# A change to a kernel

A Trainium2 kernel in raw Bass. Each change is traced through the code before it is run; then its result is given, and at the end why.

## The inputs

From the reference program:

~~~python
kernel_name = 'mk_gnn_ffn_d1_gnn_r8_8cf8da'
~~~

The reference program's inputs, by name, type and shape:

~~~text
x: float32 [12500, 256]
src: int32 [200000]
dst: int32 [200000]
L0_gnn_W0_self: float32 [256, 256]
L0_gnn_W0_neigh: float32 [256, 256]
L0_gnn_b0: float32 [256]
L0_gnn_W1_self: float32 [256, 256]
L0_gnn_W1_neigh: float32 [256, 256]
L0_gnn_b1: float32 [256]
L0_gnn_W2_self: float32 [256, 256]
L0_gnn_W2_neigh: float32 [256, 256]
L0_gnn_b2: float32 [256]
L0_ffn_attention_mask: float32 [8, 1, 1, 512]
L0_ffn_wr: float32 [256, 1]
L0_ffn_br: float32 [1]
L0_ffn_w1: float32 [256, 1024]
L0_ffn_b1: float32 [1024]
L0_ffn_w2: float32 [1024, 256]
L0_ffn_b2: float32 [256]
~~~

## The kernel

This version passes the check below. Parts that the changes do not touch are left out, as marked.

~~~python
from contextlib import ExitStack
import numpy as np
import concourse.bass as bass
from concourse import mybir
ALU = mybir.AluOpType
ACT = mybir.ActivationFunctionType
AX = mybir.AxisListType
F32 = mybir.dt.float32
BF16 = mybir.dt.bfloat16
I32 = mybir.dt.int32
P = 128
PARTS = 3
GROUP = 4
RING = 16
RING_BLOCKS = RING // GROUP
LN_EPS = 1e-5
LAYERS = 3
PEEL = 6
LAST_LOOPED = 96
# ... lines 20 to 29 stand in the diff
COUNT_RING = 4
def gnn_ffn_program(nc, x, src, dst, w_self, w_neigh, b_gnn, wr, br, w1, b1, w2, b2, out):
    N, D = x.shape
    E = src.shape[0]
    H = w1.shape[1]
    KD, KH = D // P, H // P
    NT = -(-N // P)
    TAIL_ROWS = N - (NT - 1) * P
    TILES = -(-E // P)
    TAIL_EDGES = E - (TILES - 1) * P
    BLOCKS = -(-TILES // GROUP)
    TURN_TILES = RING
    HALF_TILES = TURN_TILES // 2
    HALF_BLOCKS = HALF_TILES // GROUP
    PADDED = -(-TILES // TURN_TILES) * TURN_TILES
    PADDED_BLOCKS = PADDED // GROUP
    TURNS_PER_LAYER = PADDED // TURN_TILES
    FULL_TURNS = BLOCKS // RING_BLOCKS
    LAST_BLOCKS = BLOCKS - FULL_TURNS * RING_BLOCKS
    PAIRS = BLOCKS + NT - 1
    CHUNKS = -(-PADDED // P)
    WHOLE = TILES // P
# ... lines 52 to 55 left out
    BATCHES = NT // BATCH + 1
# ... lines 57 to 60 left out
    T0_MAX = FULL_TURNS - 1
    COUNT_GROUPS = DENSE * P // GROUP_NODES
    COUNT_TURNS = COUNT_GROUPS // 8
# ... lines 64 to 80 stand in the diff
    assert LAST_LOOPED % BATCH == 0 and FIN_BATCHES <= 2 * FIN_BUFS
    assert KD == 2 and NT > LAST_LOOPED + 1 and TAIL_EDGES < P and PADDED_BLOCKS > BLOCKS
    def rows(n):
# ... lines 84 to 90 stand in the diff
        def sb(name, shape, dt=F32):
            return ctx.enter_context(nc.sbuf_tensor(name, shape, dt))
        def psum(name, shape):
            return ctx.enter_context(nc.psum_tensor(name, shape, F32))
        def sem(name):
            return ctx.enter_context(nc.semaphore(name))
        resid = sb("resid", [P, NT, D])
# ... lines 98 to 100 left out
        idx_ring = sb("idx_ring", [P, 2, HALF_TILES], I32)
# ... lines 102 to 112 left out
        DENSE_A = COUNT_TURNS * CHUNKS_PER_BLOCK * 32
        DENSE_T = CHUNKS_PER_BLOCK * D
        dense = sb("dense", [P, 2 * (DENSE_A + DENSE_T)])
        counts = [dense[:, p * DENSE_A:(p + 1) * DENSE_A].rearrange("p (n c) -> p n c", c=CHUNKS_PER_BLOCK)
# ... lines 117 to 119 left out
        y32 = [sb(f"y32_{p}", [P, D]) for p in range(2)]
# ... lines 121 to 127 stand in the diff
            return dense[:, used[0] - cols:used[0]]
        stage = build_area(COUNT_COLS * 32).rearrange("p (k n c) -> p k n c", n=32, c=CHUNKS_PER_BLOCK)
# ... lines 130 to 143 left out
        ones = sb("ones", [P, P + 2])
        ones_bf = ones[:].bitcast(BF16)
        xb = [sb(f"xb{p}", [P, D]) for p in range(2)]
        feat = [sb(f"feat{p}", [P, D]) for p in range(2)]
        x1 = [sb(f"x1_{p}", [P, D]) for p in range(2)]
        featT = [sb(f"featT{p}", [P, KD, P]) for p in range(2)]
        split = [sb(f"split{p}", [P, PARTS, D], BF16) for p in range(2)]
# ... lines 151 to 157 stand in the diff
        rstd4 = [sb(f"rstd4_{p}", [P, BATCH]) for p in range(2)]
# ... lines 159 to 166 left out
        deg = sb("deg", [P, 1])
        inv_deg = sb("inv_deg", [P, NT])
# ... lines 169 to 179 left out
        part, trial, gains = (stats4[0][:].rearrange("p b s -> p (b s)")[:, k * TRIALS:(k + 1) * TRIALS]
                              for k in range(3))
# ... lines 182 to 185 left out
        hid = psum("hid", [P, 2, 512])
        y0 = psum("y0", [P, 512])
# ... lines 188 to 195 stand in the diff
        def product_ps(phase, p):
# ... lines 197 to 204 left out
        FREE_WINDOWS = 48
        at = [FREE_WINDOWS * D]
        def scratch(cols, dt=F32):
            a = resid[:].rearrange("p n d -> p (n d)")[:, at[0]:at[0] + cols]
            at[0] += cols
            return a if dt == F32 else a.bitcast(dt)
# ... lines 211 to 213 left out
        before = scratch(BLOCKS)
        edge_i = scratch(2 * CHUNKS * P, I32).rearrange("p (s c e) -> p s c e", s=2, e=P)
        edge_f = scratch(2 * CHUNKS * P).rearrange("p (s c e) -> p s c e", s=2, e=P)
        idx_all = scratch(CHUNKS * P, I32)
# ... lines 218 to 223 stand in the diff
        edges_loaded = sem("edges_loaded")
        last_loaded = sem("last_loaded")
        prep = sem("prep")
# ... lines 227 to 232 left out
        idx_loaded = [sem(f"idx_loaded{h}") for h in range(2)]
        ids_ready = sem("ids_ready")
# ... lines 235 to 239 left out
        groups_ready = sem("groups_ready")
# ... lines 241 to 243 left out
        count_copied = sem("count_copied")
        counts_stored = sem("counts_stored")
# ... lines 246 to 251 stand in the diff
        rows_ready = sem("rows_ready")
        slots_free = sem("slots_free")
        pool_turn = sem("pool_turn")
        dve_turn = sem("dve_turn")
        act_turn = sem("act_turn")
        onehot_ready = sem("onehot_ready")
        agg_ready = sem("agg_ready")
# ... lines 259 to 265 left out
        ln_ready = sem("ln_ready")
# ... lines 267 to 272 left out
        lo_added = sem("lo_added")
        lo_copied = sem("lo_copied")
        mid_added = sem("mid_added")
        slots_stored = [sem(f"slots_stored{k}") for k in range(4)]
        mean_ready = sem("mean_ready")
        ln_copied = sem("ln_copied")
        z_tp_ready = sem("z_tp_ready")
# ... lines 280 to 286 left out
        deg_ready = sem("deg_ready")
        inv_ready = sem("inv_ready")
# ... lines 289 to 331 left out
        def over_windows(eng, depth, loops, slot):
            at_slot = 0
            for part, (begin, end, unroll) in enumerate(loops):
                for w in range(at_slot, begin):
                    slot(w, w // 2, w % 2, None)
                with eng.Fori(0, (end - begin) // unroll) as i:
                    for j in range(unroll):
                        slot(i * unroll + (begin + j), i * (unroll // 2) + (begin + j) // 2, (begin + j) % 2,
                             (part, i, j))
                at_slot = end
# ... lines 342 to 359 stand in the diff
            return list(zip([first] + cuts, cuts + [end]))
# ... lines 361 to 368 stand in the diff
            return half - (delay - p + 1) // 2
        def col(n):
            return bass.ds(n, 1) if not isinstance(n, int) else slice(n, n + 1)
# ... lines 372 to 378 stand in the diff
            found = []
# ... lines 380 to 434 left out
        def _(sp):
# ... lines 436 to 478 left out
            with sp.Fori(1, FREE_WINDOWS // (4 * BATCH)) as turn:
                for q in range(4):
# ... lines 481 to 496 stand in the diff
                                turns = FULL_TURNS + (q < LAST_BLOCKS)
# ... lines 498 to 515 stand in the diff
                if k == FIN_AFTER_FFN:
# ... lines 517 to 528 left out
        def _(pool):
# ... lines 530 to 536 left out
            g.iota(group_base, [[GROUP_NODES * COUNT_COLS, COUNT_GROUPS]], base=0, channel_multiplier=0, **small
                   ).then_inc(consts, 1)
# ... lines 539 to 544 stand in the diff
                        pool.wait_ge(stored[p], 16 * (NT // 2) * layer)
                else:
                    for k in range(4):
                        pool.wait_ge(slots_stored[k], 16 * (1 + BATCHES // 4 + (k < 2)))
                def gather_turn(it, blocks):
                    for h in range(2):
                        pool.wait_ge(idx_loaded[h], it * 16 + idx_base)
                        for q in range(h * HALF_BLOCKS, min((h + 1) * HALF_BLOCKS, blocks)):
                            pool.wait_ge(slots_free, it * RING_BLOCKS + q + free_base)
                            pool.sem_inc(pool_turn, 1)
                            for j in range(q * GROUP, (q + 1) * GROUP):
                                i = j - h * HALF_TILES
                                g.indirect_dma_start(gath[:, j, 0:PARTS * D], None, table[layer][:, :],
                                                     bass.IndirectOffsetOnAxis(ap=idx_ring[:, h, i:i + 1], axis=0)
                                                     ).then_inc(landed[q], 16)
                idx_base, free_base = 16, 1
# ... lines 561 to 569 stand in the diff
            pe.sem_inc(slots_free, RING_BLOCKS)
            pe.sem_inc(count_used, COUNT_RING)
            pe.wait_ge(consts, N_CONSTS)
            pe.wait_ge(ident_ready, 1)
            pe.wait_ge(prep, 3)
# ... lines 575 to 629 left out
            def count_ends():
                pe.wait_ge(src_split, 1)
                sums = (TILES - 1 + 511) // 512
                for c in range(sums):
# ... lines 634 to 636 left out
                    mm(count_ps[:, 0:cols], ident[:, P - 1:P].to_broadcast([P, P]), dst_f[:, c * 512:c * 512 + cols],
# ... lines 638 to 643 stand in the diff
                def count_tile(t, stop):
                    slot = pe.snap((t + g) % COUNT_RING)
# ... lines 646 to 664 left out
                def first_half():
                    opened()
# ... lines 667 to 712 stand in the diff
                if layer == 2 and (not isinstance(n, int) or n >= 2):
# ... lines 714 to 730 left out
                def block_products(b, last_block=False):
# ... lines 732 to 735 left out
                    for j in range(GROUP):
# ... lines 737 to 741 left out
                        last = mm(low, oh, tile_rows[:, :, 2 * D:2 * D + lo_cols], start=False, **flags)
                    return last
                for k, (begin, end) in enumerate(sub_spans(pe, first, shared, parts)):
                    if 0 < k <= len(between):
                        between[k - 1]()
                    with pe.If(begin < end):
                        with pe.Fori(begin, end) as b:
# ... lines 749 to 755 stand in the diff
            pe_t0, pe_left = first_block(pe)
            pe_base = [(1, 1)] + [[pe.snap(pe_left * (RING_BLOCKS * layer) + (layer * (blocks - RING_BLOCKS * FULL_TURNS) + 1))
                                   for blocks in (PAIRS - DENSE, PADDED_BLOCKS)] for layer in range(1, LAYERS)]
            pe_groups = group_bounds(pe)
            def slot_layer0(w, half, p, part):
# ... lines 761 to 768 left out
                if isinstance(w, int) and w == COUNT_AT - 2:
                    pieces = [count_ends]
                elif slot is not None:
                    halved = isinstance(w, int) and w == COUNT_AT
                    steps = [count_group(g, b, halved) for g, b in
# ... lines 774 to 779 stand in the diff
            pe.wait_ge(w2g_loaded, 32)
            def slot_layer1(w, half, p, part):
                if exists(w - 3):
                    layer_product(2, w - 3, 1 - p)
# ... lines 784 to 790 stand in the diff
                    next(rows_step, None)
                    if exists(w):
# ... lines 793 to 814 left out
            def slot_ffn(w, half, p, part):
# ... lines 816 to 818 left out
                if exists(w - 2):
                    transposes(3, w - 2, p)
# ... lines 821 to 827 stand in the diff
                    next(rows_step, None)
                    if exists(w):
# ... lines 830 to 859 left out
        def _(dve):
# ... lines 861 to 944 left out
            def copy_chunk(c, at_c, cols):
                dve.wait_ge(edge_T, c * 2 + 1)
                v.tensor_copy(idx_all[:, bass.ds(at_c, cols)], yb[0][:, 0:cols]).then_inc(edge_T_copied, 1)
                dve.wait_ge(edge_T, c * 2 + 2)
                v.tensor_copy(dst_f[:, bass.ds(at_c, cols)], yb[1][:, 0:cols]).then_inc(edge_T_copied, 1)
            with dve.Fori(0, CHUNKS - 1) as c:
                copy_chunk(c, dve.snap(c * P), P)
            copy_chunk(CHUNKS - 1, (CHUNKS - 1) * P, PADDED - (CHUNKS - 1) * P)
# ... lines 953 to 979 stand in the diff
            dve.wait_ge(pad_ready, 1)
            over_batches(dve, slot_phase0, PREP_TURN, BATCHES)
            dve.wait_ge(w_loaded, N_WEIGHTS)
            dve.wait_ge(lo4_ready, BATCHES)
            def x_stats(phase, n, half, p, src_tile):
                v.bn_stats(stats[p][0:rows(n), :], src_tile).then_inc(stats_ready, 1)
# ... lines 986 to 997 left out
            def split_product(phase, n, p, part):
# ... lines 999 to 1006 left out
                v.tensor_tensor(resid[0:r, col(w), :], y[0:r, D:2 * D], bias[0:r, phase - 1, :],
                                ALU.add).then_inc(self_ready, 1)
                dve.wait_ge(mid_ready, upto(phase, n))
                v.tensor_tensor(split[p][0:r, 2, :], rest[0:r, :], split[p][0:r, 1, :],
                                ALU.subtract).then_inc(lo_ready, 1)
            dve_blocks = pair_blocks(dve)
            def onehots(layer, n, half, p, part, between=()):
                w = window_of(layer, n, part)
# ... lines 1015 to 1022 stand in the diff
                    dve.wait_ge(ids_ready, w + ((NT - DENSE) * layer + 1))
# ... lines 1024 to 1030 stand in the diff
                        v.tensor_tensor(onehot[:, bass.ds(pair, GROUP), :],
                                        ids.unsqueeze(1).to_broadcast([P, GROUP, P]),
                                        dst_f[:, bass.ds(tiles, GROUP)].unsqueeze(2).to_broadcast([P, GROUP, P]),
                                        ALU.is_equal).then_inc(onehot_ready, 1)
                        return
                    dve.sem_inc(dve_turn, 1)
# ... lines 1037 to 1040 left out
                    last.then_inc(onehot_ready, 1)
                spans = sub_spans(dve, first, shared, len(between) + 1)
                for (begin, end), other_work in zip(spans, between):
                    with dve.If(begin < end):
                        with dve.Fori(begin, end) as b:
                            block_onehots(b)
# ... lines 1047 to 1062 stand in the diff
                                       op1=ALU.add).then_inc(mid_added, 1)
                dve.wait_ge(mid_added, n + 1)
                v.scalar_tensor_tensor(out=mean, in0=agg[p][0:r, 0:D], scalar=inv, in1=mean, op0=ALU.mult,
                                       op1=ALU.add).then_inc(mean_ready, 1)
            def aggregate_done(layer, n, p, part):
                r, w = rows(n), window_of(layer, n, part)
                dve.wait_ge(agg_ready, n + (layer * NT + 1))
# ... lines 1070 to 1127 left out
            def count_onehots(g, bounds, halved):
# ... lines 1129 to 1151 left out
                def first_half():
                    dve.wait_ge(count_copied, g + 1)
                    dve.sem_inc(dve_turn, 1)
                    with dve.If(lo < mid):
# ... lines 1156 to 1167 stand in the diff
                    opening, *pieces = [piece for pair in steps for piece in pair]
                    opening()
# ... lines 1170 to 1178 stand in the diff
            def slot_layer1(w, half, p, part):
                if exists(w):
# ... lines 1181 to 1329 left out
        def _(act):
# ... lines 1331 to 1372 left out
            def copy_counts(j):
                def one(g):
                    act.wait_ge(count_ready, g + 1)
                    act.sem_inc(act_turn, 1)
                    a.copy(stage[:, :, j * GROUP_NODES:(j + 1) * GROUP_NODES, :].rearrange("p k n c -> p n k c"),
                           count_ps[:, 0:GROUP_NODES * COUNT_COLS].rearrange(
                               "p (n k c) -> p n k c", n=GROUP_NODES, c=CHUNKS_PER_BLOCK)).then_inc(count_copied, 1)
                return one
            def store_counts(turn):
                act.wait_ge(count_copied, turn * 8 + 10)
# ... lines 1383 to 1397 stand in the diff
                                  ).then_inc(node_rows_loaded[p], 16)
                    act.dma_start(node_rows[p][0:TAIL_ROWS, 1, :], window_rows(rows_f32[layer], NT - 1)
                                  ).then_inc(node_rows_loaded[p], 16)
                else:
                    act.dma_start(node_rows[p], window_span(rows_f32[layer], k * CHUNKS_PER_BLOCK)
# ... lines 1403 to 1413 stand in the diff
                    cols = len(batch_windows(b))
# ... lines 1415 to 1448 left out
            for k in range(4):
# ... lines 1450 to 1465 stand in the diff
                act.wait_ge(z_tp_ready, n + 1)
# ... lines 1467 to 1470 left out
            def relu0(n, p):
# ... lines 1472 to 1475 left out
                for m in range(KD):
                    last = a.activation(featT[p][:, m, 0:r], hT[:, m, 0:r], ACT.Relu, bias=bias0[:, m:m + 1])
# ... lines 1478 to 1488 stand in the diff
                    copy_zT(w - 2, p)
                slot = count_slot(w, part)
                if slot is not None:
                    odd = (w - COUNT_AT) % 2 if isinstance(w, int) else part[2]
# ... lines 1493 to 1498 stand in the diff
                    copy_rest(1, w - 4, p, part)
# ... lines 1500 to 1507 stand in the diff
                act.dma_start(w_gnn2[:, :, h * D:(h + 1) * D],
                              w.rearrange("(k p) n -> p k n", p=P)).then_inc(w2g_loaded, 16)
            act.dma_start(w1_sb, w1.rearrange("(k p) n -> p k n", p=P)).then_inc(w1_loaded, 16)
            act.wait_ge(counts_stored, 16 * (COUNT_TURNS + 1))
# ... lines 1512 to 1567 left out
        return nc.dram_tensor(name, a.shape, mybir.dt.from_np(a.dtype), kind="ExternalInput").ap()
# ... lines 1569 to 1578 left out
~~~

## The check

Each version is built for the chip and then run in the instruction-level simulator with its race detector on. The run must end, and the outputs must be finite and agree with the reference within bounds. A version can fail by a data race, a semaphore race, a deadlock, NaN or inf, wrong values, a read of memory that it has not written, or a refusal by the build. The simulator fills memory that was never written with NaN and refuses most reads of bytes that still belong to an earlier tile.

## Change 1, to the kernel above

~~~diff
--- before.py
+++ after.py
@@ -20,10 +20,11 @@
 BATCH = 4
 FIN_BUFS = 19
 DENSE = 4
+DENSE0 = 2
 CHUNKS_PER_BLOCK = 4
 GROUP_NODES = 4
 COUNT_COLS = 100
-DENSE_AT = 6
+DENSE_AT = (36, 6, 6)
 COUNT_AT = 2
 COUNT_LOOPED = 6
 SLOT_GROUPS = 4
@@ -64,17 +65,20 @@
     COUNT_END = COUNT_AT + COUNT_GROUPS // SLOT_GROUPS
     DENSE_BLOCKS = -(-NT // CHUNKS_PER_BLOCK)
     LOOPED_BLOCKS = DENSE_BLOCKS - 1
-    DENSE_LAST = DENSE_AT + LOOPED_BLOCKS
-    DENSE_WINDOWS = DENSE_LAST + 1
-    REJOINED = DENSE_WINDOWS + 2 * DENSE - 1
-    CLEAN = REJOINED + 4
-    COUNT_LOOPS = [(COUNT_LOOPED, COUNT_END, 2), (COUNT_END, LAST_LOOPED, 2)]
+    dense_nodes = (DENSE0, DENSE, DENSE)
+    DENSE_LAST = [at + LOOPED_BLOCKS for at in DENSE_AT]
+    DENSE_WINDOWS = [at + 1 for at in DENSE_LAST]
+    REJOINED = [at + 2 * k - 1 for at, k in zip(DENSE_WINDOWS, dense_nodes)]
+    CLEAN = [(at + 5) // 2 * 2 for at in REJOINED]
+    COUNT_LOOPS = [(COUNT_LOOPED, COUNT_END, 2), (DENSE_AT[0], DENSE_LAST[0], 2), (CLEAN[0], LAST_LOOPED, 2)]
+    COUNT_LOAD_LOOPS = [(COUNT_LOOPED, COUNT_END, 2), (DENSE_AT[0], DENSE_LAST[0] - 2, 2), (CLEAN[0], LAST_LOOPED, 2)]
     assert SLOT_GROUPS == 4 and (COUNT_LOOPED - COUNT_AT) % 2 == 0 and COUNT_LOOPED % 2 == 0 and COUNT_LOOPED >= 4
     TILE_BITS = TILES.bit_length()
-    DENSE_LOOPS = [(DENSE_AT, DENSE_LAST, 2), (CLEAN, LAST_LOOPED, 2)]
-    LOAD_LOOPS = [(DENSE_AT, DENSE_LAST - 2, 2), (CLEAN, LAST_LOOPED, 2)]
+    DENSE_LOOPS = [(DENSE_AT[1], DENSE_LAST[1], 2), (CLEAN[1], LAST_LOOPED, 2)]
+    LOAD_LOOPS = [(DENSE_AT[1], DENSE_LAST[1] - 2, 2), (CLEAN[1], LAST_LOOPED, 2)]
     assert COUNT_COLS == DENSE_BLOCKS * CHUNKS_PER_BLOCK and GROUP_NODES * COUNT_COLS < 512 and DENSE % 4 == 0
-    assert LOOPED_BLOCKS % 2 == 0 and CLEAN % 2 == 0 and COUNT_END % 2 == 0 and COUNT_END < LAST_LOOPED
+    assert LOOPED_BLOCKS % 2 == 0 and COUNT_END % 2 == 0 and COUNT_END + 2 <= DENSE_AT[0] and CLEAN[0] < LAST_LOOPED
+    assert DENSE0 % 2 == 0 and DENSE0 <= DENSE and DENSE_AT[1:] == (6, 6)
     assert COUNT_GROUPS == P and (NT - 1) % CHUNKS_PER_BLOCK == 1
     assert ROUNDS[0] == FFN_ROUNDS
     FIN_BATCHES = LAST_LOOPED // BATCH
@@ -84,7 +88,7 @@
         return TAIL_ROWS if isinstance(n, int) and n == NT - 1 else P
     table = [nc.dram_tensor(f"table{l}", (N, PARTS * D), BF16).ap() for l in range(LAYERS)]
     idx_dram = nc.dram_tensor("idx_dram", (P, PADDED + TURN_TILES), I32).ap()
-    rows_f32 = [None] + [nc.dram_tensor(f"rows_f32_{l}", (N, D), F32).ap() for l in range(1, LAYERS)]
+    rows_f32 = [nc.dram_tensor(f"rows_f32_{l}", (N, D), F32).ap() for l in range(LAYERS)]
     counts_dram = nc.dram_tensor("counts_dram", (DENSE_BLOCKS, P, COUNT_TURNS, CHUNKS_PER_BLOCK * 32), F32).ap()
     yw_dram = nc.dram_tensor("yw_dram", (N, D), F32).ap()
     with ExitStack() as ctx:
@@ -121,7 +125,7 @@
         group_tiles = sb("group_tiles", [1, COUNT_GROUPS // 2, 2], I32)
         group_pairs = sb("group_pairs", [1, COUNT_GROUPS // 2 + 1], I32)
         lo_sb = [sb(f"lo_sb{p}", [P, D + 1]) for p in range(2)]
-        skipped = sb("skipped", [1, 2], I32)
+        skipped = sb("skipped", [1, 4], I32)
         used = [0]
         def build_area(cols):
             used[0] += cols
@@ -151,7 +155,10 @@
         rest = sb("rest", [P, D])
         hidT = [sb(f"hidT{p}", [P, KH, P]) for p in range(2)]
         w_gnn2 = hidT[0][:].rearrange("p k n -> p (k n)").rearrange("p (k n) -> p k n", k=KD)
-        yw = [sb(f"yw{p}", [P, D]) for p in range(2)]
+        yw_both = sb("yw_both", [P, 2 * D])
+        yw = [yw_both[:, p * D:(p + 1) * D] for p in range(2)]
+        degree_parts = yw_both[:]
+        dense_deg = sb("dense_deg", [P, DENSE0])
         stats4 = [sb(f"stats4_{p}", [P, BATCH, 6]) for p in range(2)]
         mv4 = [sb(f"mv4_{p}", [P, BATCH, 2]) for p in range(2)]
         sd4 = [sb(f"sd4_{p}", [P, BATCH]) for p in range(2)]
@@ -188,8 +195,9 @@
         lo0 = psum("lo0", [P, 512])
         agg_lo = lo0[:]
         count_ps = psum("count_ps", [P, 512])
-        dense_banks = [None, (lo0[:], hid[:, 1, :]), (lo0[:], count_ps[:])]
-        dense_ps = [banks and [t[:, h * D:(h + 1) * D] for t in banks for h in range(2)] for banks in dense_banks]
+        dense_banks = [(count_ps[:],), (lo0[:], hid[:, 1, :]), (lo0[:], count_ps[:])]
+        dense_ps = [[t[:, h * D:(h + 1) * D] for t in banks for h in range(2)] for banks in dense_banks]
+        assert [len(sums) for sums in dense_ps] == list(dense_nodes)
         window_ids = [None if bank is None else [bank[:, p * P:(p + 1) * P] for p in range(2)]
                       for bank in (hid[:, 0, :], count_ps[:], None)]
         yb = [y0[:], hid[:, 0, :]]
@@ -218,6 +226,7 @@
         win_cnt = scratch(1)
         win_block = scratch(NT + 2, I32).rearrange("p (j t) -> p j t", t=2)
         shifted = scratch(NT, I32).rearrange("p (t j) -> p t j", t=2)
+        first_blocks = scratch(1, I32)[0:1, :]
         assert at[0] <= LAST_LOOPED * D
         consts = sem("consts")
         w_loaded = sem("w_loaded")
@@ -246,6 +255,10 @@
         counts_loaded = [sem(f"counts_loaded{p}") for p in range(2)]
         node_rows_loaded = [sem(f"node_rows_loaded{p}") for p in range(2)]
         dense_done = sem("dense_done")
+        rows0_stored = sem("rows0_stored")
+        degrees_summed = sem("degrees_summed")
+        dense_deg_ready = sem("dense_deg_ready")
+        dense_inv_ready = sem("dense_inv_ready")
         y32_stored = [sem(f"y32_stored{p}") for p in range(2)]
         landed = [sem(f"landed{q}") for q in range(RING_BLOCKS)]
         w2g_loaded = sem("w2g_loaded")
@@ -342,18 +355,21 @@
             for w in range(at_slot, NT + depth):
                 slot(w, w // 2, w % 2, None)
         def window_of(layer, n, part):
-            if layer == 0 or not exists(n):
+            k, at = dense_nodes[layer], DENSE_WINDOWS[layer]
+            if not exists(n):
                 return n
             if isinstance(n, int):
-                if n < DENSE_WINDOWS:
-                    return n + DENSE
-                if n < REJOINED:
-                    turn, other = divmod(n - DENSE_WINDOWS, 2)
-                    return DENSE_WINDOWS + DENSE + turn if other else turn
+                if n < at:
+                    return n + k
+                if n < REJOINED[layer]:
+                    turn, other = divmod(n - at, 2)
+                    return at + k + turn if other else turn
                 return n
-            return n + DENSE if part[0] == 0 else n
+            return n + k if part[0] <= dense_loop(layer) else n
+        def dense_loop(layer):
+            return 1 if layer == 0 else 0
         def gathered(layer, w):
-            return layer == 0 or not isinstance(w, int) or w >= DENSE
+            return not isinstance(w, int) or w >= dense_nodes[layer]
         def sub_spans(eng, first, end, parts):
             shift = parts.bit_length() - 1
             cuts = [eng.snap((first * (parts - k) + end * k) >> shift) for k in range(1, parts)]
@@ -361,8 +377,10 @@
         def parity(w, p):
             return w % 2 if isinstance(w, int) else p
         def first_block(eng):
-            return (eng.value_load(skipped[0:1, 0:1], min_val=0, max_val=T0_MAX),
-                    eng.value_load(skipped[0:1, 1:2], min_val=1, max_val=FULL_TURNS))
+            return (eng.value_load(skipped[0:1, 2:3], min_val=0, max_val=T0_MAX),
+                    eng.value_load(skipped[0:1, 3:4], min_val=1, max_val=FULL_TURNS))
+        def first_turn(eng):
+            return eng.value_load(skipped[0:1, 0:1], min_val=0, max_val=T0_MAX)
         def exists(n):
             return not isinstance(n, int) or 0 <= n < NT
         def earlier(half, p, delay):
@@ -372,7 +390,7 @@
         def half_of(layer, half, part, w):
             if isinstance(w, int):
                 return w // 2
-            return half + DENSE // 2 if layer and part[0] == 0 else half
+            return half + dense_nodes[layer] // 2 if part[0] <= dense_loop(layer) else half
         def window_rows(t, n):
             return t[n * P:n * P + rows(n), :] if isinstance(n, int) else t[bass.ds(n * P, P), :]
         def pair_blocks(eng):
@@ -481,16 +499,27 @@
                     load_x(turn, q)
             sp.wait_ge(steps_ready, 1)
             t0, turns_left = first_block(sp)
+            skip0 = first_turn(sp)
+            last_turn = sp.snap(t0 + turns_left, min_val=1, max_val=FULL_TURNS)
+            later_t0 = sp.value_load(skipped[0:1, 1:2], min_val=0, max_val=T0_MAX)
             sp.dma_start(idx_dram[:, 0:PADDED], idx_all[:, 0:PADDED]).then_inc(idx_stored, 16)
-            sp.dma_start(idx_dram[:, PADDED:PADDED + TURN_TILES], idx_all[:, bass.ds(t0 * TURN_TILES, TURN_TILES)]
+            sp.dma_start(idx_dram[:, PADDED:PADDED + TURN_TILES], idx_all[:, bass.ds(later_t0 * TURN_TILES, TURN_TILES)]
                          ).then_inc(idx_stored, 16)
             sp.wait_ge(idx_stored, 32)
             for h in range(2):
-                sp.dma_start(idx_ring[:, h, :], idx_dram[:, h * HALF_TILES:(h + 1) * HALF_TILES]).then_inc(idx_loaded[h], 16)
+                sp.dma_start(idx_ring[:, h, :], idx_dram[:, bass.ds(skip0 * TURN_TILES + h * HALF_TILES, HALF_TILES)]
+                             ).then_inc(idx_loaded[h], 16)
             sp.dma_start(src_low.bitcast(I32), idx_dram[:, 0:PADDED]).then_inc(src_loaded, 16)
             over_batches(sp, load_x, FREE_WINDOWS // (4 * BATCH), BATCHES)
+            sp.wait_ge(ln_ready, BATCHES)
+            sp.dma_start(rows_f32[0][0:(NT - 1) * P, :].rearrange("(b p) d -> p b d", p=P), resid[:, 0:NT - 1, :]
+                         ).then_inc(rows0_stored, 16)
+            sp.dma_start(window_rows(rows_f32[0], NT - 1), resid[0:TAIL_ROWS, NT - 1, :]).then_inc(rows0_stored, 16)
             for layer in range(LAYERS):
                 def relay_turn(it, blocks):
+                    turn_at = nc.s_assert_within(
+                        sp.snap(it + skip0), 0, FULL_TURNS,
+                        skip_runtime_bounds_check_because="turns after the skipped ones, in all FULL_TURNS and a last one")
                     for h in range(2):
                         for q in range(h * HALF_BLOCKS, (h + 1) * HALF_BLOCKS):
                             if q < blocks:
@@ -498,18 +527,18 @@
                                 sp.wait_ge(landed[q], it * (16 * GROUP) + landed_base[q < LAST_BLOCKS])
                             sp.sem_inc(rows_ready, 1)
                         sp.dma_start(idx_ring[:, h, :],
-                                     idx_dram[:, bass.ds(it * TURN_TILES + (h + 2) * HALF_TILES, HALF_TILES)]
+                                     idx_dram[:, bass.ds(turn_at * TURN_TILES + (h + 2) * HALF_TILES, HALF_TILES)]
                                      ).then_inc(idx_loaded[h], 16)
                 landed_base = [turns_left * (16 * GROUP * layer) + 16 * GROUP * (layer * more + 1) if layer else 16 * GROUP
                                for more in range(2)]
-                with sp.Fori(t0 if layer else 0, FULL_TURNS) as it:
+                with sp.Fori(t0 if layer else 0, last_turn) as it:
                     relay_turn(it, RING_BLOCKS)
-                relay_turn(FULL_TURNS, LAST_BLOCKS)
+                relay_turn(last_turn, LAST_BLOCKS)
             for h in range(2):
-                sp.wait_ge(idx_loaded[h], turns_left * (16 * (LAYERS - 1)) + 16 * (TURNS_PER_LAYER + LAYERS))
+                sp.wait_ge(idx_loaded[h], turns_left * (16 * (LAYERS - 1)) + last_turn * 16 + 16 * (1 + LAYERS))
             for p in range(2):
                 sp.wait_ge(yw_stored[p], 16 * (FIN_AFTER_FFN * BATCH // 2))
-            sp.wait_ge(dense_done, DENSE_BLOCKS * (LAYERS - 1))
+            sp.wait_ge(dense_done, DENSE_BLOCKS * LAYERS)
             for k in range(FIN_BATCHES):
                 if k == FIN_AFTER_SUMS:
                     sp.wait_ge(agg_ready, NT * LAYERS)
@@ -539,6 +568,7 @@
             g.iota(node_rev[:], [[-P, NT]], base=N, channel_multiplier=-1, **small).then_inc(consts, 1)
             pool.wait_ge(steps_ready, 1)
             t0, turns_left = first_block(pool)
+            last_turn = pool.snap(t0 + turns_left, min_val=1, max_val=FULL_TURNS)
             for layer in range(LAYERS):
                 if layer:
                     for p in range(2):
@@ -561,9 +591,9 @@
                 if layer:
                     idx_base = turns_left * (16 * layer) + 16 * (layer + 1)
                     free_base = turns_left * (RING_BLOCKS * layer) + (RING_BLOCKS * layer + 1)
-                with pool.Fori(t0 if layer else 0, FULL_TURNS) as it:
+                with pool.Fori(t0 if layer else 0, last_turn) as it:
                     gather_turn(it, RING_BLOCKS)
-                gather_turn(FULL_TURNS, LAST_BLOCKS)
+                gather_turn(last_turn, LAST_BLOCKS)
         @block.tensor
         def _(pe):
             mm = nc.tensor.matmul
@@ -638,6 +668,12 @@
                        start=True, stop=True).then_inc(ends_bcast, 1)
                 pe.wait_ge(ends_done, sums + 1)
                 nc.tensor.transpose(count_ps[0:1, 0:P], ends_count, ident[:]).then_inc(group_T, 1)
+            def dense_degrees():
+                pe.wait_ge(degrees_summed, COUNT_TURNS - 1)
+                pe.wait_ge(count_copied, COUNT_GROUPS + 2)
+                for w in range(DENSE0):
+                    last = mm(count_ps[:, w:w + 1], degree_parts[:, w * P:(w + 1) * P], ones[:, 0:1], start=True, stop=True)
+                last.then_inc(dense_deg_ready, 1)
             def count_group(g, bounds, halved):
                 lo, end = bounds
                 flags = dict(start=False, skip_group_check=True)
@@ -667,46 +703,49 @@
                     count_tiles(lo, mid)
                 return [first_half, lambda: closed(mid)]
             def dense_block(layer, k, p, last_block=False):
-                done = 0 if layer == 1 else DENSE_BLOCKS // 2 + (p == 0)
+                done = layer * (DENSE_BLOCKS // 2 + (p == 0))
                 if isinstance(k, int):
                     pe.wait_ge(counts_loaded[p], 16 * (done + k // 2 + 1))
-                    pe.wait_ge(node_rows_loaded[p], 16 * (done + k // 2 + 1 + (layer - 1) * (p == 0) + last_block))
+                    pe.wait_ge(node_rows_loaded[p], 16 * (done + k // 2 + 1 + layer * (p == 0) + last_block))
                 else:
                     pe.wait_ge(counts_loaded[p], (k - p) * 8 + 16 * (done + 1))
-                    pe.wait_ge(node_rows_loaded[p], (k - p) * 8 + 16 * (done + 1 + (layer - 1) * (p == 0)))
+                    pe.wait_ge(node_rows_loaded[p], (k - p) * 8 + 16 * (done + 1 + layer * (p == 0)))
                 for c in range(2 if last_block else CHUNKS_PER_BLOCK):
                     if c == CHUNKS_PER_BLOCK // 2:
                         yield
                     r = TAIL_ROWS if last_block and c == 1 else P
-                    for w in range(DENSE):
+                    for w in range(dense_nodes[layer]):
                         ends = last_block and c == 1
                         last = mm(dense_ps[layer][w], counts[p][0:r, w * P:(w + 1) * P, c], node_rows[p][0:r, c, :],
                                   start=False, stop=ends, skip_group_check=True)
                 last.then_inc(dense_done, 1)
             def dense_step(layer, s, p, part):
                 if isinstance(s, int):
-                    if s == DENSE_AT - 1:
+                    at = DENSE_AT[layer]
+                    if s == at - 1:
+                        if layer == 0:
+                            pe.wait_ge(dense_inv_ready, 1)
                         for t in dense_banks[layer]:
                             mm(t[:, 0:1], zeros[:], ones_bf[:, 0:1], start=True, stop=False, skip_group_check=True)
-                    elif s == DENSE_LAST:
+                    elif s == DENSE_LAST[layer]:
                         yield from dense_block(layer, LOOPED_BLOCKS, 0, last_block=True)
-                    elif DENSE_AT <= s < DENSE_LAST:
-                        yield from dense_block(layer, s - DENSE_AT, (s - DENSE_AT) % 2)
-                elif part[0] == 0:
-                    yield from dense_block(layer, s - DENSE_AT, part[2])
+                    elif at <= s < DENSE_LAST[layer]:
+                        yield from dense_block(layer, s - at, (s - at) % 2)
+                elif part[0] == dense_loop(layer):
+                    yield from dense_block(layer, s - DENSE_AT[layer], part[2])
             def aggregate(layer, n, half, p, part, between=()):
                 between = list(between)
                 w = window_of(layer, n, part)
                 if not gathered(layer, w):
                     for other_work in between:
                         other_work()
-                    pe.wait_ge(dense_done, layer * DENSE_BLOCKS)
+                    pe.wait_ge(dense_done, (layer + 1) * DENSE_BLOCKS)
                     pe.wait_ge(agg_ready, layer * NT + n)
                     pe.sem_inc(agg_ready, 1)
                     return
                 first, shared = pe_blocks(half_of(layer, half, part, w), parity(w, p))
-                if layer and isinstance(n, int) and n == 0:
-                    first = pe.snap(pe_t0 * RING_BLOCKS)
+                if isinstance(n, int) and n == 0:
+                    first = pe.snap(pe_t0 * RING_BLOCKS) if layer else 0
                 parts = 1
                 while parts < len(between) + 1:
                     parts *= 2
@@ -749,7 +788,7 @@
                             block_products(b).then_inc(slots_free, 1)
                 block_products(shared, last_block=True).then_inc(agg_ready, 1)
                 if isinstance(n, int) and n == NT - 1:
-                    pe.wait_ge(rows_ready, pe_base[layer][1] + (PADDED_BLOCKS - 1))
+                    pe.wait_ge(rows_ready, (pe_t0 + pe_left) * RING_BLOCKS + pe_base[layer][1] + (RING_BLOCKS - 1))
                     pe.wait_ge(agg_ready, (layer + 1) * NT)
                     pe.sem_inc(slots_free, PADDED_BLOCKS - BLOCKS + 1)
             pe.wait_ge(steps_ready, 1)
@@ -774,6 +813,14 @@
                              zip(groups_of(slot), pe_groups(slot, w == COUNT_AT if part is None else part[2] == 0))]
                     opening, *pieces = [piece for pair in steps for piece in pair]
                     opening()
+                rows_step = dense_step(0, w, p, part)
+                dense_slot = part[0] == dense_loop(0) if part else DENSE_AT[0] <= w <= DENSE_LAST[0]
+                if dense_slot:
+                    pieces = [lambda: next(rows_step, None)] * 2
+                else:
+                    next(rows_step, None)
+                if isinstance(w, int) and w == COUNT_END:
+                    dense_degrees()
                 if exists(w):
                     aggregate(0, w, half, p, part, pieces)
             over_windows(pe, 4, COUNT_LOOPS, slot_layer0)
@@ -784,7 +831,7 @@
                 if exists(w - 2):
                     transposes(2, w - 2, p)
                 rows_step = dense_step(1, w, p, part)
-                dense_slot = part[0] == 0 if part else DENSE_AT <= w <= DENSE_LAST
+                dense_slot = part[0] == 0 if part else DENSE_AT[1] <= w <= DENSE_LAST[1]
                 if dense_slot:
                     aggregate(1, w, half, p, part, [lambda: next(rows_step, None)] * 2)
                 else:
@@ -821,7 +868,7 @@
                 if exists(w - 4):
                     ffn_down(w - 4, p)
                 rows_step = dense_step(2, w, p, part)
-                dense_slot = part[0] == 0 if part else DENSE_AT <= w <= DENSE_LAST
+                dense_slot = part[0] == 0 if part else DENSE_AT[1] <= w <= DENSE_LAST[1]
                 if dense_slot:
                     aggregate(2, w, half, p, part, [up] + [lambda: next(rows_step, None)] * 2)
                 else:
@@ -953,27 +1000,39 @@
             dve.wait_ge(edge_T_copied, 2 * CHUNKS + 2)
             v.memset(weight[:], 0.0).then_inc(prep, 1)
             dve.wait_ge(prep, 9)
+            RING_BITS = RING_BLOCKS.bit_length() - 1
+            for k, nodes in enumerate(dense_nodes[:2]):
+                v.tensor_scalar(skipped[0:1, k:k + 1], win_block[0:1, nodes // 2, 0:1], RING_BITS, None,
+                                ALU.arith_shift_right).then_inc(prep, 1)
+            dve.wait_ge(prep, 11)
+            v.tensor_scalar(skipped[0:1, 0:2], skipped[0:1, 0:2], T0_MAX, None, ALU.min).then_inc(prep, 1)
+            dve.wait_ge(prep, 12)
+            v.tensor_tensor(skipped[0:1, 2:3], skipped[0:1, 1:2], skipped[0:1, 0:1], ALU.subtract).then_inc(prep, 1)
+            v.tensor_scalar(skipped[0:1, 3:4], skipped[0:1, 1:2], -1, FULL_TURNS, ALU.mult, ALU.add).then_inc(prep, 1)
+            v.tensor_scalar(first_blocks, skipped[0:1, 0:1], RING_BITS, None, ALU.logical_shift_left).then_inc(prep, 1)
+            dve.wait_ge(prep, 15)
+            win_flat = win_block[0:1, :, :].rearrange("p j t -> p (j t)")
+            v.tensor_tensor(win_flat, win_flat, first_blocks.to_broadcast([1, NT + 2]), ALU.subtract).then_inc(prep, 1)
+            dve.wait_ge(prep, 16)
+            v.tensor_scalar(win_flat, win_flat, 0, None, ALU.max).then_inc(prep, 1)
+            dve.wait_ge(prep, 17)
             half = NT // 2
             v.tensor_scalar(shifted[0:1, 0, :], win_block[0:1, 0:half, 1], BLOCK_BITS, None,
                             ALU.logical_shift_left).then_inc(prep, 1)
             v.tensor_scalar(shifted[0:1, 1, :], win_block[0:1, 1:half + 1, 0], 2 * BLOCK_BITS, None,
                             ALU.logical_shift_left).then_inc(prep, 1)
-            dve.wait_ge(prep, 11)
+            dve.wait_ge(prep, 19)
             v.tensor_tensor(shifted[0:1, 0, :], shifted[0:1, 0, :], shifted[0:1, 1, :],
                             ALU.bitwise_or).then_inc(prep, 1)
-            dve.wait_ge(prep, 12)
+            dve.wait_ge(prep, 20)
             v.tensor_tensor(win_blocks[0:1, :], shifted[0:1, 0, :], win_block[0:1, 0:half, 0],
                             ALU.bitwise_or).then_inc(prep, 1)
-            RING_BITS = RING_BLOCKS.bit_length() - 1
-            v.tensor_scalar(skipped[0:1, 0:1], win_block[0:1, DENSE // 2, 0:1], RING_BITS, None,
-                            ALU.arith_shift_right).then_inc(prep, 1)
-            dve.wait_ge(prep, 14)
-            v.tensor_scalar(skipped[0:1, 0:1], skipped[0:1, 0:1], T0_MAX, None, ALU.min).then_inc(prep, 1)
-            dve.wait_ge(prep, 15)
-            v.tensor_scalar(skipped[0:1, 1:2], skipped[0:1, 0:1], -1, FULL_TURNS, ALU.mult, ALU.add).then_inc(prep, 1)
-            dve.wait_ge(prep, 16)
+            dve.wait_ge(prep, 21)
             dve.sem_inc(steps_ready, 1)
+            dve.sem_inc(onehot_ready, DENSE0)
+            dve.sem_inc(ids_ready, DENSE0)
             dve_t0, dve_left = first_block(dve)
+            dve_skip0 = first_turn(dve)
             dve_base = [2] + [dve.snap(dve_left * (RING_BLOCKS * layer) + (RING_BLOCKS * layer + 2))
                               for layer in range(1, LAYERS)]
             v.memset(resid[:, LAST_LOOPED:NT, :], 0.0).then_inc(pad_ready, 1)
@@ -1015,8 +1074,8 @@
                 if not gathered(layer, w):
                     return
                 first, shared = dve_blocks(half_of(layer, half, part, w), parity(w, p))
-                if layer and isinstance(n, int) and n == 0:
-                    first = dve.snap(dve_t0 * RING_BLOCKS)
+                if isinstance(n, int) and n == 0:
+                    first = dve.snap(dve_t0 * RING_BLOCKS) if layer else 0
                 ids = window_ids[layer] and window_ids[layer][p]
                 if ids is not None:
                     v.tensor_scalar(ids, iota_row[:], window_base[:, col(w)], None, ALU.add).then_inc(ids_ready, 1)
@@ -1024,7 +1083,7 @@
                     dve.sem_inc(dve_turn, 1)
                 def block_onehots(b):
                     pair, tiles = dve.snap(((b + w) % RING_BLOCKS) * GROUP), nc.s_assert_within(
-                        dve.snap(b * GROUP), 0, (BLOCKS - 1) * GROUP,
+                        dve.snap((b + dve_skip0 * RING_BLOCKS) * GROUP), 0, (BLOCKS - 1) * GROUP,
                         skip_runtime_bounds_check_because="blocks are counted from the sorted edges, below BLOCKS")
                     dve.wait_ge(slots_free, b + dve_base[layer])
                     if ids is not None:
@@ -1047,16 +1106,24 @@
                     other_work()
                 with dve.Fori(spans[-1][0], shared + 1) as b:
                     block_onehots(b)
-            def mean_done(n, p):
-                r = rows(n)
+            def mean_done(n, p, part):
+                r, w = rows(n), window_of(0, n, part)
+                mean, inv = feat[p][0:r, :], inv_deg[0:r, col(w)]
+                if not gathered(0, w):
+                    dve.wait_ge(agg_ready, n + 1)
+                    for signal in (deg_ready, inv_ready, lo_added, mid_added):
+                        dve.sem_inc(signal, 1)
+                    dve.wait_ge(dense_inv_ready, 1)
+                    dve.wait_ge(z_tp_ready, n - 1)
+                    v.tensor_scalar(mean, dense_ps[0][w][0:r, :], inv, None, ALU.mult).then_inc(mean_ready, 1)
+                    return
                 dve.wait_ge(lo_copied, n + 1)
                 v.tensor_scalar(deg[0:r, :], lo_sb[p][0:r, D:D + 1], 1.0, None, ALU.max).then_inc(deg_ready, 1)
                 dve.wait_ge(deg_ready, n + 1)
-                v.reciprocal(inv_deg[0:r, col(n)], deg[0:r, :]).then_inc(inv_ready, 1)
+                v.reciprocal(inv, deg[0:r, :]).then_inc(inv_ready, 1)
                 dve.wait_ge(inv_ready, n + 1)
                 if not isinstance(n, int) or n >= 2:
                     dve.wait_ge(z_tp_ready, n - 1)
-                mean, inv = feat[p][0:r, :], inv_deg[0:r, col(n)]
                 v.tensor_scalar(mean, lo_sb[p][0:r, 0:D], inv, None, ALU.mult).then_inc(lo_added, 1)
                 dve.wait_ge(lo_added, n + 1)
                 v.scalar_tensor_tensor(out=mean, in0=agg[p][0:r, D:2 * D], scalar=inv, in1=mean, op0=ALU.mult,
@@ -1156,12 +1223,26 @@
                         with dve.Fori(lo, mid) as t:
                             tile_onehots(t)
                 return [first_half, lambda: rest_onehots(mid)]
+            def sum_degrees(turn):
+                dve.wait_ge(count_copied, turn * 8 + 10)
+                dve.sem_inc(dve_turn, 1)
+                v.tensor_reduce(degree_parts[:, bass.ds(turn * 32, 32)], stage.rearrange("p k n c -> p n k c"), AX.XY,
+                                ALU.add).then_inc(degrees_summed, 1)
+            def dense_inverse():
+                dve.wait_ge(dense_deg_ready, 1)
+                v.tensor_scalar(dense_deg[:], count_ps[:, 0:DENSE0], 1.0, None, ALU.max).then_inc(groups_ready, 1)
+                dve.wait_ge(groups_ready, 11)
+                v.reciprocal(inv_deg[:, 0:DENSE0], dense_deg[:]).then_inc(dense_inv_ready, 1)
             def slot_layer0(w, half, p, part):
                 pieces = []
                 slot = count_slot(w, part)
                 if isinstance(w, int) and w == COUNT_AT - 2:
                     pieces = [split_sources]
                 elif slot is not None:
+                    if isinstance(w, int) and w % 2 == 0 and w > COUNT_AT:
+                        sum_degrees((w - COUNT_AT) // 2 - 1)
+                    elif part and part[2] == 0:
+                        sum_degrees(part[1] + ((COUNT_LOOPED - COUNT_AT) // 2 - 1))
                     halved = isinstance(w, int) and w == COUNT_AT
                     steps = [count_onehots(g, b, halved) for g, b in
                              zip(groups_of(slot), dve_groups(slot, w == COUNT_AT if part is None else part[2] == 0))]
@@ -1170,9 +1251,13 @@
                 if exists(w):
                     onehots(0, w, half, p, part, pieces)
                 if exists(w - 1):
-                    mean_done(w - 1, 1 - p)
+                    mean_done(w - 1, 1 - p, part)
                 if exists(w - 4):
+                    if isinstance(w, int) and w == 4:
+                        dve.wait_ge(rows0_stored, 32)
                     split_product(1, w - 4, p, part)
+                if isinstance(w, int) and w == COUNT_END:
+                    dense_inverse()
             over_windows(dve, 4, COUNT_LOOPS, slot_layer0)
             dve.wait_ge(self_ready, NT)
             dve.wait_ge(count_copied, COUNT_GROUPS + 2)
@@ -1383,15 +1468,17 @@
                 act.dma_start(counts_dram[:, :, bass.ds(turn, 1), :].rearrange("c l o x -> l (c o) x"),
                               stage.rearrange("p k n c -> p k (n c)")).then_inc(counts_stored, 16)
             def load_dense(layer, k, p, last_block=False):
-                free = layer * DENSE_BLOCKS - DENSE_BLOCKS
+                free = layer * DENSE_BLOCKS
+                turns = dense_nodes[layer] * P // 32
                 if isinstance(k, int) and k < 2:
-                    if layer > 1:
+                    if layer:
                         act.wait_ge(dense_done, free)
                 else:
                     act.wait_ge(dense_done, k + (free - 1))
-                act.dma_start(counts[p].rearrange("p n c -> p (n c)"),
-                              counts_dram[k if isinstance(k, int) else bass.ds(k, 1)].rearrange(
-                                  "l t x -> l (t x)" if isinstance(k, int) else "o l t x -> (o l) (t x)")
+                block_counts = counts_dram[k] if isinstance(k, int) else counts_dram[bass.ds(k, 1)].rearrange(
+                    "o l t x -> (o l) t x")
+                act.dma_start(counts[p].rearrange("p n c -> p (n c)")[:, 0:turns * CHUNKS_PER_BLOCK * 32],
+                              block_counts[:, 0:turns, :].rearrange("l t x -> l (t x)")
                               ).then_inc(counts_loaded[p], 16)
                 if last_block:
                     act.dma_start(node_rows[p][:, 0, :], window_rows(rows_f32[layer], NT - 2)
@@ -1403,11 +1490,11 @@
                                   ).then_inc(node_rows_loaded[p], 16)
             def load_step(layer, s, part):
                 if isinstance(s, int):
-                    k = s - (DENSE_AT - 1)
+                    k = s - (DENSE_AT[layer] - 1)
                     if 0 <= k <= LOOPED_BLOCKS:
                         load_dense(layer, k, k % 2, k == LOOPED_BLOCKS)
-                elif part[0] == 0:
-                    load_dense(layer, s - (DENSE_AT - 1), (part[2] + 1) % 2)
+                elif part[0] == dense_loop(layer):
+                    load_dense(layer, s - (DENSE_AT[layer] - 1), (part[2] + 1) % 2)
             def slot_phase0(turn, q):
                 b, p = batch(turn, q, 0), q % 2
                 if b is not None:
@@ -1450,16 +1537,20 @@
                 act.sem_inc(slots_stored[k], 16)
             over_batches(act, slot_phase0, 0, BATCHES)
             act.wait_ge(w_loaded, N_WEIGHTS)
-            def copy_low(n, p):
+            def copy_low(n, p, part):
                 r = rows(n)
                 act.wait_ge(agg_ready, n + 1)
+                if not gathered(0, window_of(0, n, part)):
+                    act.sem_inc(lo_copied, 1)
+                    return
                 if not isinstance(n, int) or n >= 2:
                     act.wait_ge(mean_ready, n - 1)
                 a.copy(lo_sb[p][0:r, :], agg_lo[0:r, 0:D + 1]).then_inc(lo_copied, 1)
-            def copy_rows(n, p):
+            def copy_rows(n, p, part):
                 if not isinstance(n, int) or n >= 2:
                     act.wait_ge(z_tp_ready, n - 1)
-                a.copy(xb[p][0:rows(n), :], resid[0:rows(n), col(n), :].rearrange("p n d -> p (n d)")
+                w = window_of(0, n, part)
+                a.copy(xb[p][0:rows(n), :], resid[0:rows(n), col(w), :].rearrange("p n d -> p (n d)")
                        ).then_inc(ln_copied, 1)
             def copy_zT(n, p):
                 r = rows(n)
@@ -1478,11 +1569,11 @@
                 last.then_inc(featT_ready, 1)
             def slot_layer0(w, half, p, part):
                 if exists(w - 1):
-                    copy_low(w - 1, 1 - p)
+                    copy_low(w - 1, 1 - p, part)
                 if exists(w - 4):
                     copy_product(1, w - 4, earlier(half, p, 4), p)
                 if exists(w - 1):
-                    copy_rows(w - 1, 1 - p)
+                    copy_rows(w - 1, 1 - p, part)
                 if exists(w - 3):
                     relu0(w - 3, 1 - p)
                 if exists(w - 2):
@@ -1493,6 +1584,8 @@
                     turn = slot // 2 if isinstance(w, int) else part[1] + (COUNT_LOOPED - COUNT_AT) // 2
                     if not odd:
                         act.wait_ge(counts_stored, turn * 16 + 16)
+                        if not isinstance(turn, int) or turn:
+                            act.wait_ge(degrees_summed, turn)
                     for k, g in enumerate(groups_of(slot)):
                         copy_counts(odd * SLOT_GROUPS + k)(g)
                 if exists(w - 4):
@@ -1500,8 +1593,12 @@
                     store_parts(1, w - 4, p, part)
                 if slot is not None and odd:
                     store_counts(turn)
+                if isinstance(w, int) and w == DENSE_AT[0] - 1:
+                    act.wait_ge(counts_stored, 16 * (COUNT_TURNS + 1))
+                    act.wait_ge(rows0_stored, 32)
+                load_step(0, w, part)
             act.sem_inc(counts_stored, 16)
-            over_windows(act, 4, COUNT_LOOPS, slot_layer0)
+            over_windows(act, 4, COUNT_LOAD_LOOPS, slot_layer0)
             act.wait_ge(mm_ready, NT)
             act.wait_ge(hT_ready, NT)
             for h, w in enumerate((w_neigh[2], w_self[2])):
~~~

### Trace

Step 1. Inventory, in diff order.
- Constants: `DENSE0 = 2`, `DENSE_AT = (36, 6, 6)`; per-layer `DENSE_LAST`, `DENSE_WINDOWS`, `REJOINED`, `CLEAN`; new `COUNT_LOOPS` and `COUNT_LOAD_LOOPS`.
- Buffers: `rows_f32[0]`, `skipped` of 4 words, `yw_both`/`degree_parts`, `dense_deg`, `first_blocks`; `dense_banks[0]` is `count_ps`.
- Semaphores: `rows0_stored`, `degrees_summed`, `dense_deg_ready`, `dense_inv_ready`.
- `window_of`, `gathered`, `half_of`, `first_block`, `first_turn`.
- SP: index offsets, stores of `resid`, turn counts. Pool: turn counts.
- PE: `dense_degrees`, three-layer `dense_block`, final row wait.
- DVE: `prep` chain, shifted `win_block`, one-hot tile offset, `mean_done`, `sum_degrees`, `dense_inverse`.
- ACT: layer 0 loads, `copy_low`, `copy_rows`, stage reuse wait.

Step 2. Sizes. `COUNT_COLS` = 100 gives 25 blocks, and `(NT - 1) % 4 == 1` gives NT = 98. COUNT_GROUPS = 128, COUNT_TURNS = 16, COUNT_END = 34. `DENSE_LAST` = 60/30/30, `DENSE_WINDOWS` = 61/31/31, `REJOINED` = 64/38/38, `CLEAN` = 68/42/42. Layers 1 and 2 keep their old numbers. Layer 0 loops are (6,34), (36,60), (68,96); the ACT's second ends at 58. All assertions hold.

Step 3. Is `window_of(0, ...)` a permutation? n = 0..60 gives 2..62; 61 gives 0; 62 gives 63; 63 gives 1; 64 onward is n. Loops 0 and 1 reach back to slot 6-4 = 2 and forward to 59, always n+2. Loop 2 begins at 68, whose oldest n is 64. Each window appears once, and gathered windows ascend.

Step 4. The `prep` chain. From 9: two shifts 11, min 12, three operations 15, subtract 16, max 17, two shifts 19, OR 20, OR 21. Each dependent operation has its wait, which the Trainium skill's VectorE page demands for a same-engine read after a write. The integers are small, so fp32 arithmetic is exact. `skipped` reads `win_block` before it is rebased, behind wait 11. `first_blocks` is one word and is written before it is read.

Step 5. Turn arithmetic. Let s be skip0, L the later skip, F FULL_TURNS. `t0` = L-s, `turns_left` = F-L, `last_turn` = F-s.
- `idx_loaded`: layer 0 ends at 16(last+2); layer 1 asks at it = t0 for 16·last+32. Equal. The closing wait is 16(last+2·left+4), the total of all loads.
- `idx_dram` last slice: turn_at = F reads from 16(F+1) = PADDED, where the `later_t0` tiles were copied; its end is PADDED+16, in bounds.
- `slots_free`: 4, plus layer 0's total of 4(last+1); layer 1's first need is 4·last+5, the completion of last-turn slot 0.
- `landed`: 64·last+64·(1+more), right for both kinds of q.
- `rows_ready`: layer 0's final wait is 4·last+4, layer 1's is 4·last+4·left+8. Both equal the increments.

Step 6. Does `onehot_ready` stay aligned? DVE adds 2, and the first pair is block 0, window 2. Layer 0 makes BLOCKS-4s+NT-3 pairs, so the count ends at PAIRS-4s. Layer 1's base is PAIRS-4-4L+1; adding b = 4(L-s) and w = 4 gives PAIRS-4s+1, exactly one more. The PE wait line itself is left out. `ids_ready` likewise: 2+96 = 98, and layer 1 asks w = 4 for 99. One-hot tiles add `dve_skip0 * RING_BLOCKS` back, so rebased blocks still compare the true edges.

Step 7. Can `sum_degrees` read a stage half overwritten? Slot 4 sums turn 0; loop slots 6..32 sum turns 1..14, making 15 increments. Each waits for `turn * 8 + 10` copies, the threshold `store_counts` uses. Before refilling, ACT waits `degrees_summed >= turn`. Turn 15 is not summed, but windows 0 and 1 need only columns 0..255, turns 0..7. For a deadlock, DVE slot w would have to wait for work that needs DVE slot w; it waits for groups closed in slot w-1, whose one-hots were already issued. No cycle closes there.

Step 8. Degrees. `stage` viewed as p n k c and reduced over XY leaves [128, 32]; the matmul with `ones[:, 0:1]` sums the source partitions into one column per window. PE waits for 15 sums and 130 copies. DVE reads `count_ps` after `dense_deg_ready`; PE clears the bank at slot 35 only after `dense_inv_ready`. The wait `groups_ready, 11` needs ten earlier increments, which are in left-out lines, as is the fill of `ones`.

Step 9. The accumulation in `count_ps`. The `start=True` matmul at slot 35 clears the written bits of the whole bank over all four quadrants, as the Trainium skill's PSUM page states. Column 0 holds 0 with its bit set; the others overwrite first. Two windows of 256 fp32 fill the 2 KiB bank, and no second start follows. Readers are DVE at n = 61 and 63, after `dense_done` 25 through `agg_ready`. In layer 1 `count_ps` holds window ids, written by the same DVE later.

Step 10. Loads of layer 0. k = 0 at slot 35, loop 36..57 gives k = 1..22, then 23 and 24 plain; parity follows (part[2]+1)%2. PE takes block k at slot k+36. Reuse waits `dense_done >= k-1`, so block k-2 is done. Parity 0 has 13 count loads and 14 row loads per layer, matching `done` and `layer * (p == 0)`. Only 8 turns are fetched, 1024 words, which windows 0 and 1 fit.

Step 11. These loads land on `dense`, which also holds `stage` and other build areas. ACT first waits for all 16 count stores; `degrees_summed >= 15` came at turn 15. The PE's count matmuls finished before the copies. Lines 130 to 143 are left out, so every tenant of that area cannot be named.

Step 12. Does `resid` reach `rows_f32[0]` before it is overwritten? `dve.wait_ge(rows0_stored, 32)` stands before the first `split_product`, and ACT waits the same before loading. SP issues the store before its relay, after `ln_ready` reaches BATCHES, which does not depend on the relay. The increment of `ln_ready` is not printed.

Step 13. Is the bare `act.sem_inc(lo_copied, 1)` able to satisfy n = 60's wait while that copy is in flight? The increment sits in ACT slot 62. ACT slot 61 stores the parts of 57, whose `lo_ready` comes from DVE slot 61 after `mean_done(60)` has passed its `lo_copied` wait. The wait in `store_parts` is left out, yet it must follow that data. PE's `agg_ready` increment is guarded by a wait for n, and DVE's own signals were all awaited for n = 60.

Step 14. Mean for n = 61: it waits `z_tp_ready` 60, so `feat[1]` is free, reads one PSUM operand and writes SBUF. `copy_rows` takes `resid` at w = 0, and the split writes the same w. `inv_deg` columns 0 and 1 come from `dense_inverse`; later layers index by w. New SBUF space is a few words.

Step 15. Weighing. The counts agree wherever they are printed. The riskiest new access is the overwrite of `dense` at slot 35 during layer 0, closed by the waits for `counts_stored` and `degrees_summed`; next is the `resid` store, closed by `rows0_stored`. What remains are unseen lines: `groups_ready`, `ln_ready`, build-area tenants and register use. The forecast is a pass, with a data race as the likeliest alternative.

Verdict before the run: it passes the check (chance of passing: 77 in 100).

### Result

The version read memory that it had not written, or went out of bounds.

~~~text
RuntimeError: Attempt to read data for sbuf tensor resid (id: 6) accessed memory that's partially uninitialized
~~~

## Trying a fix

The message says that an operand in `resid` covers some bytes never written; it names no instruction. `win_block` is cut from `resid` by `scratch(NT + 2, I32)`: 100 words, 50 pairs, for NT = 98. The kernel before the change reads pair starts 0 to 49 and pair ends 0 to 48 through `0:half` and `1:half + 1`, with half = 49. These are words 0 to 98, the NT + 1 window bounds. Word 99 only completes the last pair, and its producer, in left-out lines, likely never writes it. Change 1 flattens the whole area into `win_flat`, so the new subtract reads word 99; the max uses the same view. The repair must confine both to the NT + 1 bounds. Narrowing the view serves both, while filling word 99 would only feed an unused value.

~~~diff
--- before.py
+++ after.py
@@ -1012,6 +1012,6 @@
             v.tensor_scalar(first_blocks, skipped[0:1, 0:1], RING_BITS, None, ALU.logical_shift_left).then_inc(prep, 1)
             dve.wait_ge(prep, 15)
-            win_flat = win_block[0:1, :, :].rearrange("p j t -> p (j t)")
-            v.tensor_tensor(win_flat, win_flat, first_blocks.to_broadcast([1, NT + 2]), ALU.subtract).then_inc(prep, 1)
+            win_flat = win_block[0:1, :, :].rearrange("p j t -> p (j t)")[:, 0:NT + 1]
+            v.tensor_tensor(win_flat, win_flat, first_blocks.to_broadcast([1, NT + 1]), ALU.subtract).then_inc(prep, 1)
             dve.wait_ge(prep, 16)
             v.tensor_scalar(win_flat, win_flat, 0, None, ALU.max).then_inc(prep, 1)
~~~

The subtract and the max now touch words 0 to 98, exactly those that the later shifts and ORs read, so word 99 is left alone. Both operands keep equal shapes, and no semaphore count or space total changes. The run stopped early, before layer 0, so a later fault in the stores, the dense loads or the reuse of `dense` could still show. That, and the unseen producer of `win_block`, are the main risks; a pass is more likely. Chance of passing: 71 in 100.

The patched version passed the check.

The run confirms that keeping the subtract and the max off word 99 clears the refusal, and no second fault showed; the patched version was not run on a chip. The patch cures the stray read and gives up no overlap and no part of the change. That the producer of `win_block` leaves word 99 unwritten was a guess at left-out lines before the run. The pass bears it out, because the patch takes only that word out of the two operations. No other printed place needs the same mend.

## Why change 1 failed

The deciding rule, refusing a read of memory that was never written, comes from the stated check. Before the change the printed consumers of `win_block` were protected by their slices, which stopped short of the word that pads the pair layout. By the printed code a chip would not be harmed (not run): that word would get a meaningless value in place, no printed line uses it, and the other words are computed element by element.

The trace in hindsight. Step 4 went wrong. It counted the `prep` chain correctly, 9 to 21, and checked that `first_blocks` is written before it is read, but never asked whether every word of `win_flat` had been. It took for granted that a buffer read safely before is fully written.

The printed code raises the doubt: the allocation is `scratch(NT + 2, I32)` with an even NT, and a buffer rounded up for a `t=2` view is where an unwritten tail is to be expected. The new operand was the first printed access to reach that tail.

Step 15 then placed the risk in the `dense` overwrite and the `resid` store and left this new read out. The turn arithmetic of step 5, the pair count of step 6 and the load counts of step 10 stand when recounted, and the patched version keeps those lines.

To carry over. When a change applies an in-place operation to a whole buffer that was formerly read only by slices, compare the last element of the new operand with the last element the old slices reached, above all where the size was padded for a paired view.
